# A change to a kernel

A Trainium2 kernel in raw Bass. Each change is traced through the code before it is run; then its result is given, and at the end why.

## The inputs

The reference program's inputs, by name, type and shape:

~~~text
x: float32 [32, 256, 56, 56]
L0_conv_qk_w: float32 [512, 256]
L0_conv_v_w: float32 [256, 256]
~~~

## The kernel

This version passes the check below. Lines that stand in the diff are not repeated here, as marked.

~~~python
import concourse.bass as bass
from concourse import mybir
from contextlib import ExitStack
F32 = mybir.dt.float32
F16 = mybir.dt.float16
ALU = mybir.AluOpType
ACT = mybir.ActivationFunctionType
AX = mybir.AxisListType.X
WS = 7
SIDE = 56
NW = SIDE // WS
PIX = SIDE * SIDE
TOK = WS * WS
SLOT = 64
P = 128
HEADS, DH = 4, 64
# ... lines 17 to 26 stand in the diff
GN_EPS = 1e-5
SCALE = DH ** -0.5
def view(a, offset, dims):
    return bass.AP(a.tensor, a.offset + offset, [list(a.ap[0]), *[list(d) for d in dims]])
def window_attention(nc, x, qk_wt, v_wt, sel, grp, out):
    images = x.shape[0]
    x_d = x.rearrange("b (t p) h w -> b t p (h w)", p=P)
    out_d = out.rearrange("b (t p) h w -> b t p (h w)", p=P)
    ctx = ExitStack()
    with ctx:
        def sb(name, shape, dt):
            return ctx.enter_context(nc.sbuf_tensor(name, shape, dt))
        def pb(name, shape, dt=F32):
            return ctx.enter_context(nc.psum_tensor(name, shape, dt))
        def sem(name):
            return ctx.enter_context(nc.semaphore(name))
        img = sb("img", [P, 2, TILES, PIX], F32)
        xn_hi = sb("xn_hi", [P, 2, TILES, NW * NW * SLOT], F16)
        xn_lo = sb("xn_lo", [P, 2, TILES, NW * NW * SLOT], F16)
        q_hi = sb("q_hi", [P, 2, NW, P], F16)
        q_lo = sb("q_lo", [P, 2, NW, P], F16)
        k_hi = sb("k_hi", [P, 2, PIX], F16)
        k_lo = sb("k_lo", [P, 2, PIX], F16)
        w_f = sb("w_f", [P, TILES, 768], F32)
        w_hi = sb("w_hi", [P, TILES, 768], F16)
        w_lo = sb("w_lo", [P, TILES, 768], F16)
        select = sb("select", [P, TOK], F16)
        group_mean = sb("group_mean", [P, P], F32)
        smax = sb("smax", [P, 2, NW], F32)
        shifted = sb("shifted", [P, 2, GROUP], F32)
        exps = sb("exps", [P, 2, GROUP], F32)
        sums = sb("sums", [P, 2, NW], F32)
        rsum = sb("rsum", [P, 2, NW], F32)
        probs = sb("probs", [P, 2, GROUP], F32)
        p_hi = sb("p_hi", [P, 2, NW, P], F16)
        p_lo = sb("p_lo", [P, 2, NW, P], F16)
        pt = sb("pt", [P, 2, 2, GROUP], F16)
        v_hi = sb("v_hi", [P, 2, NW, P], F16)
        v_lo = sb("v_lo", [P, 2, NW, P], F16)
        o_sb = sb("o_sb", [P, 2, GROUP], F32)
        bn = sb("bn", [P, TILES, NCH, 6], F32)
        mv = sb("mv", [P, 2, TILES], F32)
        dev = sb("dev", [P, 3, TILES], F32)
        gstat = sb("gstat", [P, 2, TILES], F32)
        norm = sb("norm", [P, 2, TILES], F32)
        xt = sb("xt", [P, 2, GROUP], F32)
        ext = sb("ext", [P, 8], F32)
        ext_all = sb("ext_all", [P, 8], F32)
        amax = sb("amax", [P, 2], F32)
        inv_w = sb("inv_w", [P, 2], F32)
        rec_w = sb("rec_w", [P, 2], F32)
        mul_w = sb("mul_w", [P, 2], F32)
        sq_w = sb("sq_w", [P, 1], F32)
        exp_scale = sb("exp_scale", [P, 1], F32)
        v_scale = inv_w[:, 1:2]
        half = sb("half", [P, TILES], F32)
        ps_s = pb("ps_s", [P, 512])
        ps_q = pb("ps_q", [P, 512])
        ps_k = pb("ps_k", [P, 512])
        ps_v = [pb(f"ps_v{i}", [P, 512]) for i in range(2)]
        ps_t = pb("ps_t", [P, 2, 512])
        ps_o = pb("ps_o", [P, 512])
# ... lines 89 to 100 stand in the diff
            sem, ("s_const", "s_zero", "s_zimg", "s_half", "s_ext", "s_all", "s_w", "s_wprep"))
        block = ctx.enter_context(nc.Block())
        class At:
            def __init__(self, it):
                self.it = it
            def step(self, g):
                return self.it * (2 * STEPS) + (AHEAD + g + 1)
            def keys(self, g):
# ... lines 109 to 121 stand in the diff
            return view(a, WS * SIDE * r, [[WS, NW], [SIDE, WS], [1, WS]])
        def tokens(a, dilated, r, w):
            if dilated:
                return view(a, SIDE * r + w, [[NW * SIDE, WS], [NW, WS]])
            return view(a, WS * SIDE * r + WS * w, [[SIDE, WS], [1, WS]])
        def slotted(a, first=0, pitch=SLOT):
            return view(a, first, [[pitch, NW], [1, TOK]])
        def by_window(a):
# ... lines 130 to 149 stand in the diff
                sp.dma_start(img[:, par, t, :], x_d[i, t]).then_inc(s_load[t], 16)
            def store(i, t, par):
                sp.dma_start(out_d[i, t], img[:, par, t, :]).then_inc(s_store[t], 16)
            for t in range(TILES):
                load(0, t, 0)
            sp.wait_ge(s_zimg, 1)
            sp.wait_ge(s_add, AHEAD)
            for t in range(TILES):
                load(1, t, 1)
            def image(at, m, nxt):
                sp.wait_ge(s_add, at.step(m * STEPS + STEPS - 1))
                for t in range(TILES):
                    store(at.it * 2 + m, t, m)
                if nxt is not None:
                    for t in range(TILES):
                        sp.wait_ge(s_store[t], at.it * 32 + 16 * (m + 1))
                        load(nxt, t, m)
            with sp.Fori(0, images // 2 - 1) as it:
                for m in range(2):
                    image(At(it), m, it * 2 + (m + 2))
            image(At(images // 2 - 1), 0, images - 1)
            image(At(images // 2 - 1), 1, None)
            for t in range(TILES):
                sp.wait_ge(s_store[t], 16 * images)
        @block.tensor
        def _(pe):
            mm = nc.tensor.matmul
            def three(o, stat, mov, first, last):
                mm(o, stat[0], mov[0], start=first, stop=False)
                mm(o, stat[0], mov[1], start=False, stop=False)
                return mm(o, stat[1], mov[0], start=False, stop=last)
            def project(bank, dil, r, hp, col):
                for c in range(TILES):
                    w = slice(col + P * hp, col + P * hp + P)
                    mov = [slotted(a[:, dil, c, :], r * NW * SLOT) for a in (xn_hi, xn_lo)]
                    last = three(bank[:, 0:GROUP], (w_hi[:, c, w], w_lo[:, c, w]), mov, c == 0, c == TILES - 1)
# ... lines 186 to 203 stand in the diff
                mm(ps_g[:, 2:4], group_mean[:], dev[:, 2, :], start=True, stop=True).then_inc(s_var, 1)
            def scores(at, g):
                m, dil, r, hp = place(g)
                pe.wait_ge(s_qlo, at.step(g))
                if not dil:
                    pe.wait_ge(s_klo, at.keys(g))
                pe.wait_ge(s_shift, at.step(g - 1))
                for w in range(NW):
                    f = three(ps_s[:, w * TOK:w * TOK + TOK], (q_hi[:, g % 2, w, :], q_lo[:, g % 2, w, :]),
# ... lines 213 to 219 stand in the diff
                        f = mm(ps_t[:, k, w * TOK:w * TOK + TOK], part[:, g % 2, w, :], select[:],
                               start=True, stop=True)
                f.then_inc(s_turn, 1)
            def values(at, g):
                m, dil, r, hp = place(g)
                pe.wait_ge(s_vlo, at.step(g - 2))
                cols = slice(512 + P * hp, 512 + P * hp + P)
                for w in range(0, NW, 2):
                    for c in range(TILES):
                        at_w = slice((r * NW + w) * SLOT, (r * NW + w + 2) * SLOT)
                        f = three(ps_v[g % 2][:, w * DH:w * DH + P], [a[:, dil, c, at_w] for a in (xn_hi, xn_lo)],
                                  (w_hi[:, c, cols], w_lo[:, c, cols]), c == 0, c == TILES - 1)
                f.then_inc(s_v, 1)
            def mix(at, g):
                pe.wait_ge(s_osb, at.step(g - 1))
                pe.wait_ge(s_pt, at.step(g))
                pe.wait_ge(s_vlo, at.step(g))
                for w in range(NW):
                    t = slice(w * TOK, w * TOK + TOK)
# ... lines 239 to 275 stand in the diff
                return nc.scalar.activation(o, i, ACT.Copy)
            def q_part(at, g):
                act.wait_ge(s_q, at.step(g))
                for h in range(2):
                    o = slice(64 * h, 64 * h + 64)
                    f = copy(slotted(q_hi[o, g % 2, 0, :], 64 * h, P), by_window(ps_q[o, 0:GROUP]))
                f.then_inc(s_qhi, 1)
            def k_part(at, g):
# ... lines 284 to 300 stand in the diff
                    o = slice(64 * h, 64 * h + 64)
                    f = copy(slotted(p_hi[o, g % 2, 0, :], 64 * h, P), by_window(probs[o, g % 2, :]))
# ... lines 303 to 313 stand in the diff
                act.wait_ge(s_mix, at.step(g))
                act.wait_ge(s_add, at.step(g - 2))
                nc.scalar.activation(o_sb[:, g % 2, :], ps_o[:, 0:GROUP], ACT.Copy,
                                     scale=v_scale).then_inc(s_osb, 1)
            def v_part(at, g):
                act.wait_ge(s_v, at.step(g))
                for odd in range(2):
                    for h in range(2):
                        src = ps_v[g % 2][64 * odd:64 * odd + 64, :].rearrange("p (j n) -> p j n", n=P)
# ... lines 323 to 343 stand in the diff
            act.dma_start(select[:], sel).then_inc(s_const, 16)
# ... lines 345 to 362 stand in the diff
            def q_part(at, g):
                dve.wait_ge(s_qhi, at.step(g))
                for h in range(2):
                    o = slice(64 * h, 64 * h + 64)
                    f = V.tensor_tensor(slotted(q_lo[o, g % 2, 0, :], 64 * h, P), by_window(ps_q[o, 0:GROUP]),
                                        slotted(q_hi[o, g % 2, 0, :], 64 * h, P), ALU.subtract)
                f.then_inc(s_qlo, 1)
            def k_part(at, g):
                m, dil, r, hp = place(g)
                dve.wait_ge(s_khi, at.keys(g))
                V.tensor_tensor(windows(k_lo[:, hp, :], dil, r), by_row(ps_k[:, 0:GROUP]),
                                windows(k_hi[:, hp, :], dil, r), ALU.subtract).then_inc(s_klo, 1)
            def stats(at, m, t, c):
                if c == 0:
                    dve.wait_ge(s_load[t], at.image(m, 16))
                V.bn_stats(bn[:, t, c, :], img[:, m % 2, t, c * CH:c * CH + CH]).then_inc(s_bn, 1)
            def aggregate(at, m):
                for t in range(TILES):
                    f = V.bn_aggr(mv[:, :, t], bn[:, t, :, :])
                f.then_inc(s_mv, 1)
            def deviation(at, m):
                dve.wait_ge(s_mean, at.image(m))
                V.tensor_tensor(dev[:, 0, :], ps_g[:, 0:2], mv[:, 0, :], ALU.subtract)
                V.tensor_scalar(gstat[:, 0, :], ps_g[:, 0:2], -1.0, None, ALU.mult).then_inc(s_dev1, 1)
                dve.wait_ge(s_dev1, at.image(m))
                V.tensor_tensor(dev[:, 1, :], dev[:, 0, :], dev[:, 0, :], ALU.mult).then_inc(s_dev2, 1)
                dve.wait_ge(s_dev2, at.image(m))
                V.tensor_tensor(dev[:, 2, :], dev[:, 1, :], mv[:, 1, :], ALU.add).then_inc(s_dev, 1)
# ... lines 391 to 416 stand in the diff
                    for h in range(2):
                        src = ps_v[g % 2][64 * odd:64 * odd + 64, :].rearrange("p (j n) -> p j n", n=P)
                        at_h = (slice(64 * h, 64 * h + 64), g % 2, slice(odd, NW, 2), slice(DH * h, DH * h + DH))
# ... lines 420 to 448 stand in the diff
            zeros(xn_hi[:, :, :, :].bitcast(F32))
# ... lines 450 to 455 stand in the diff
                    stats(zero, 0, t, c)
            dve.wait_ge(s_bn, TILES * NCH)
            aggregate(zero, 0)
            deviation(zero, 0)
            group_variance(zero, 0)
            dve.wait_ge(s_w, 32)
            for n, (cols, op) in enumerate((((0, 512), ALU.max), ((0, 512), ALU.min), ((512, 768), ALU.max), ((512, 768), ALU.min))):
                V.tensor_reduce(ext[:, 2 * n:2 * n + 2], w_f[:, :, cols[0]:cols[1]], axis=AX, op=op).then_inc(s_ext, 1)
            dve.wait_ge(s_all, 1)
            V.tensor_reduce(amax[:], ext_all[:].rearrange("p (a b) -> p a b", b=4), axis=AX, op=ALU.max).then_inc(s_ext, 1)
            dve.wait_ge(s_ext, 5)
            V.tensor_scalar(inv_w[:], amax[:], 1e-30, 1.0 / W_TOP, ALU.max, ALU.mult).then_inc(s_ext, 1)
            dve.wait_ge(s_ext, 6)
            V.reciprocal(mul_w[:], inv_w[:]).then_inc(s_ext, 1)
            V.tensor_tensor(sq_w[:], inv_w[:, 0:1], inv_w[:, 0:1], ALU.mult).then_inc(s_ext, 1)
            dve.wait_ge(s_ext, 8)
            V.tensor_scalar(exp_scale[:], sq_w[:], SCALE, None, ALU.mult).then_inc(s_wprep, 1)
            for n, cols in enumerate(((0, 512), (512, 768))):
                V.tensor_scalar(w_f[:, :, cols[0]:cols[1]], w_f[:, :, cols[0]:cols[1]], mul_w[:, n:n + 1], None,
                                ALU.mult).then_inc(s_ext, 1)
            dve.wait_ge(s_ext, 10)
# ... lines 477 to 491 stand in the diff
            def scale_of(at, m):
                pool.wait_ge(s_gstat, at.image(m))
                G.tensor_tensor(out=norm[:, 0, :], in0=gstat[:, 1, :], in1=half[:], op=ALU.pow).then_inc(s_rstd, 1)
                pool.wait_ge(s_rstd, at.image(m))
# ... lines 496 to 502 stand in the diff
                m, dil, r, hp = place(g)
                pool.wait_ge(s_osb, at.step(g))
                pool.wait_ge(s_add, at.step(g - 1))
                acc = windows(img[:, m, hp, :], dil, r)
# ... lines 507 to 526 stand in the diff
            G.memset(q_lo[:, :, :].bitcast(F32), 0.0).then_inc(s_zero, 1)
            G.memset(p_lo[:, :, :, :].bitcast(F32), 0.0).then_inc(s_zero, 1)
            G.memset(v_hi[:, :, :, :].bitcast(F32), 0.0).then_inc(s_zero, 1)
# ... lines 530 to 539 stand in the diff
            pool.wait_ge(s_ext, 4)
# ... lines 541 to 554 stand in the diff
    from concourse.bass_utils import run_bass_kernel_spmd
    sel = np.zeros((P, TOK), np.float16)
    for h in range(2):
        for a in range(WS):
            for b in range(WS):
                sel[SLOT * h + WS * a + b, WS * a + b] = 1
    grp = np.kron(np.eye(P // 8), np.full((8, 8), 0.125)).astype(np.float32)
    nc = bacc.Bacc("TRN2", target_bir_lowering=False, num_devices=1)
    arrays = {
        "x_dram": np.ascontiguousarray(x),
        "qk_wt_dram": np.ascontiguousarray(np.asarray(L0_conv_qk_w).T),
        "v_wt_dram": np.ascontiguousarray(np.asarray(L0_conv_v_w).T),
        "sel_dram": sel,
        "grp_dram": grp,
    }
    args = [nc.dram_tensor(n, a.shape, mybir.dt.from_np(a.dtype), kind="ExternalInput").ap()
            for n, a in arrays.items()]
    out = nc.dram_tensor("out_dram", arrays["x_dram"].shape, F32, kind="ExternalOutput").ap()
    window_attention(nc, *args, out)
    r = run_bass_kernel_spmd(nc, [arrays], core_ids=[0])
    return r.results[0]["out_dram"]
~~~

## The check

Each version is built for the chip and then run in the instruction-level simulator with its race detector on. The run must end, and the outputs must be finite and agree with the reference within bounds. A version can fail by a data race, a semaphore race, a deadlock, NaN or inf, wrong values, a read of memory that it has not written, or a refusal by the build. The simulator fills memory that was never written with NaN and refuses most reads of bytes that still belong to an earlier tile. The race detector takes semaphore waits and drains, with what follows from them, as order. Queue order serves between TensorE's matmuls and transposes, except in the row-tile case below; on another engine it does not order a compute instruction's write after an earlier compute instruction's read, whatever the distance. It also counts as data races, when nothing orders them, two engines on one PSUM bank and 32-partition quadrant, reads included; two matmuls from different row tiles of one tiling mode into one bank and quadrant; and two Pool instructions in which different Q7 cores both read or both write the same 16 partitions, the cores being counted from each operand's start partition. A wait on an engine's compute instruction covers its earlier compute instructions. Most reads of SBUF or PSUM bytes last written under another tensor's name are refused, padding included.

## Change 1, to the kernel above

~~~diff
--- before.py
+++ after.py
@@ -17,10 +17,17 @@
 TILES = 2
 GROUP = NW * TOK
 STEPS = 32
-ZEROS = 11
-LAG_SUM, LAG_PARTS, LAG_TURN, LAG_V, LAG_MIX = 1, 2, 3, 3, 4
-LEAD_Q = 2
-AHEAD = 8
+ZEROS = 14
+LAG_SCORES, LAG_MAX, LAG_SHIFT = 0, 0, 0
+LAG_EXP, LAG_SUM, LAG_DIVIDE = 1, 1, 2
+LAG_P = 3
+LAG_V = 3
+LAG_TURN, LAG_PT = 5, 5
+LAG_MIX, LAG_OSB, LAG_ADD = 6, 5, 6
+LAG_Q, LAG_K = -2, -3
+FIRST = -3
+MOST = 6
+AHEAD = 10
 CH = 448
 NCH = PIX // CH
 W_TOP = 4.0
@@ -89,12 +96,12 @@
         ps_g = ps_k[:, 448:452]
         s_scores, s_max, s_shift, s_exp, s_sum, s_rsum, s_norm = map(
             sem, ("s_scores", "s_max", "s_shift", "s_exp", "s_sum", "s_rsum", "s_norm"))
-        s_phi, s_plo, s_turn, s_pt, s_v, s_vhi, s_vlo, s_mix, s_osb, s_add = map(
-            sem, ("s_phi", "s_plo", "s_turn", "s_pt", "s_v", "s_vhi", "s_vlo", "s_mix", "s_osb", "s_add"))
+        s_phi, s_plo_a, s_plo_b, s_turn, s_pt, s_v, s_vhi, s_vlo, s_mix, s_osb, s_add = map(
+            sem, ("s_phi", "s_plo_a", "s_plo_b", "s_turn", "s_pt", "s_v", "s_vhi", "s_vlo", "s_mix", "s_osb", "s_add"))
         s_q, s_k, s_qhi, s_qlo, s_khi, s_klo = map(sem, ("s_q", "s_k", "s_qhi", "s_qlo", "s_khi", "s_klo"))
         s_bn, s_mv, s_mean, s_dev1, s_dev2, s_dev, s_var, s_gstat, s_rstd, s_nmean = map(
             sem, ("s_bn", "s_mv", "s_mean", "s_dev1", "s_dev2", "s_dev", "s_var", "s_gstat", "s_rstd", "s_nmean"))
-        s_xhi, s_xlo = map(sem, ("s_xhi", "s_xlo"))
+        s_xt, s_xhi, s_xlo = map(sem, ("s_xt", "s_xhi", "s_xlo"))
         s_load = [sem(f"s_load{t}") for t in range(TILES)]
         s_store = [sem(f"s_store{t}") for t in range(TILES)]
         s_const, s_zero, s_zimg, s_half, s_ext, s_all, s_w, s_wprep = map(
@@ -109,13 +116,13 @@
                 return self.it * 32 + (16 * (g // STEPS) + g % STEPS + 1)
             def image(self, m, per=1):
                 return self.it * (2 * per) + (m + 1) * per
-            def chunk(self, m, n, per=1):
-                return self.it * (64 * per) + (32 * m + n + 1) * per
+            def chunk(self, m, n):
+                return self.it * 64 + (32 * m + n + 1)
         def place(g):
             s = g % STEPS
             return (g // STEPS) % 2, s // 16, (s // 2) % 8, s % 2
-        def live(g, last):
-            return last is None or g < last
+        def due(j, span):
+            return span is None or span[0] <= j < span[1]
         def windows(a, dilated, r):
             if dilated:
                 return view(a, SIDE * r, [[1, NW], [NW * SIDE, WS], [NW, WS]])
@@ -130,20 +137,21 @@
             return a.rearrange("p (w t) -> p w t", t=TOK)
         def by_row(a):
             return a.rearrange("p (w a b) -> p w a b", w=NW, b=WS)
-        STATS = {9: [(0, 0), (0, 1), (0, 2)], 10: [(0, 3), (0, 4)], 11: [(0, 5), (0, 6)],
-                 12: [(1, 0), (1, 1), (1, 2)], 13: [(1, 3), (1, 4)], 14: [(1, 5), (1, 6)]}
-        AGGREGATE, MEAN, VARIANCE, NORMAL = 15, 16, 17, 17
-        ORDER = []
-        for n in range(16):
-            ORDER.append((18 + n // 2 if n < 6 else 15 + n, 0, n // 2, n % 2))
-            ORDER.append((21 + n, 1, n // 2, n % 2))
-        ORDER.sort()
+        STATS = {10: [(0, 0), (0, 1), (0, 2)], 11: [(0, 3), (0, 4)], 12: [(0, 5), (0, 6)],
+                 13: [(1, 0), (1, 1), (1, 2)], 14: [(1, 3), (1, 4)], 15: [(1, 5), (1, 6)]}
+        AGGREGATE, MEAN, VARIANCE = 16, 17, 18
+        FIRST_CHUNK, SPREAD = 19, 18.8
+        ORDER = [(int(FIRST_CHUNK + SPREAD * n / 31), n // 16, n % 16 // 2, n % 2) for n in range(32)]
+        assert all(step - LAG_V >= 16 * kind + 2 * r + 1 for step, kind, r, t in ORDER)
+        assert ORDER[31][0] < STEPS + LAG_ADD
         BEFORE = sum(step < STEPS for step, *_ in ORDER)
-        CHUNK_OF = {(kind, r, t): n for n, (_, kind, r, t) in enumerate(ORDER)}
-        def chunks(g):
+        def chunk_of(dil, r):
+            return 16 * dil + 2 * r + 1
+        def chunks(g, first, span):
             s = g % STEPS
-            return [(g // STEPS + (step < STEPS), n, kind, r, t)
-                    for n, (step, kind, r, t) in enumerate(ORDER) if step % STEPS == s]
+            found = [(g // STEPS + (step < STEPS), n, kind, r, t) for n, (step, kind, r, t) in enumerate(ORDER)
+                     if step % STEPS == s and due(g, span)]
+            return found[:1] if first else found[1:]
         @block.sync
         def _(sp):
             def load(i, t, par):
@@ -186,18 +194,19 @@
                 return last
             def project_q(at, g):
                 m, dil, r, hp = place(g)
-                pe.wait_ge(s_xlo, at.chunk(g // STEPS, CHUNK_OF[dil, r, 1]))
+                if dil:
+                    pe.wait_ge(s_xlo, at.chunk(g // STEPS, chunk_of(dil, r)))
                 pe.wait_ge(s_qlo, at.step(g - 1))
                 project(ps_q, dil, r, hp, 0).then_inc(s_q, 1)
             def project_k(at, g, wait=True):
                 m, dil, r, hp = place(g)
+                if hp == 0:
+                    pe.wait_ge(s_xlo, at.chunk(g // STEPS, chunk_of(dil, r)))
                 if wait:
                     pe.wait_ge(s_klo, at.keys(g) - 1)
                 project(ps_k, dil, r, hp, 256).then_inc(s_k, 1)
-            def mean(at, m, first=False):
+            def mean(at, m):
                 pe.wait_ge(s_mv, at.image(m))
-                if not first:
-                    pe.wait_ge(s_klo, at.keys(STEPS * (m - 1) + 15))
                 mm(ps_g[:, 0:2], group_mean[:], mv[:, 0, :], start=True, stop=True).then_inc(s_mean, 1)
             def variance(at, m):
                 pe.wait_ge(s_dev, at.image(m))
@@ -213,7 +222,8 @@
                               [tokens(a[:, hp, :], dil, r, w) for a in (k_hi, k_lo)], True, True)
                 f.then_inc(s_scores, 1)
             def turn(at, g):
-                pe.wait_ge(s_plo, at.step(g))
+                pe.wait_ge(s_plo_a, at.step(g))
+                pe.wait_ge(s_plo_b, at.step(g))
                 pe.wait_ge(s_pt, at.step(g - 1))
                 for k, part in enumerate((p_hi, p_lo)):
                     for w in range(NW):
@@ -239,37 +249,37 @@
                     f = three(ps_o[:, t], (v_hi[:, g % 2, w, :], v_lo[:, g % 2, w, :]),
                               (pt[:, g % 2, 0, t], pt[:, g % 2, 1, t]), True, True)
                 f.then_inc(s_mix, 1)
-            def step(at, g, last=None):
-                if live(g, last):
-                    scores(at, g)
-                    if g % STEPS == MEAN:
-                        mean(at, g // STEPS + 1)
-                    if g % STEPS == VARIANCE:
-                        variance(at, g // STEPS + 1)
-                if live(g - LAG_TURN, last):
+            def step(at, g, span=None):
+                if due(g - LAG_MIX, span):
+                    mix(at, g - LAG_MIX)
+                if due(g - LAG_TURN, span):
                     turn(at, g - LAG_TURN)
-                if live(g, last):
-                    project_q(at, g + LEAD_Q)
-                if live(g - LAG_V, last):
+                if g % STEPS == MEAN and due(g, span):
+                    mean(at, g // STEPS + 1)
+                if g % STEPS == VARIANCE and due(g, span):
+                    variance(at, g // STEPS + 1)
+                if due(g - LAG_V, span):
                     values(at, g - LAG_V)
-                if live(g, last) and not place(g + LEAD_Q)[1]:
-                    project_k(at, g + LEAD_Q)
-                mix(at, g - LAG_MIX)
+                if due(g - LAG_SCORES, span):
+                    scores(at, g - LAG_SCORES)
+                if due(g - LAG_Q, span):
+                    project_q(at, g - LAG_Q)
+                if due(g - LAG_K, span) and not place(g - LAG_K)[1]:
+                    project_k(at, g - LAG_K, g > LAG_K)
             zero = At(0)
             pe.wait_ge(s_const, 32)
-            mean(zero, 0, True)
+            mean(zero, 0)
             variance(zero, 0)
             pe.wait_ge(s_wprep, 3)
             pe.wait_ge(s_zero, ZEROS)
-            for g in range(LEAD_Q):
-                project_q(zero, g)
-                project_k(zero, g, g > 0)
+            for g in range(FIRST, 0):
+                step(zero, g, (0, STEPS))
             pe.wait_ge(s_xlo, BEFORE)
             with pe.Fori(0, images // 2) as it:
                 for g in range(2 * STEPS):
                     step(At(it), g)
-            for g in range(2 * STEPS, 2 * STEPS + LAG_MIX):
-                step(At(images // 2 - 1), g, 2 * STEPS)
+            for g in range(2 * STEPS, 2 * STEPS + MOST):
+                step(At(images // 2 - 1), g, (0, 2 * STEPS))
         @block.scalar
         def _(act):
             def copy(o, i):
@@ -284,17 +294,9 @@
                 m, dil, r, hp = place(g)
                 act.wait_ge(s_k, at.keys(g))
                 copy(windows(k_hi[:, hp, :], dil, r), by_row(ps_k[:, 0:GROUP])).then_inc(s_khi, 1)
-            def x_part(at, m, n, kind, r, t, first=False):
-                if n == 0:
-                    act.wait_ge(s_nmean, at.image(m))
-                if not first or n >= 2:
-                    act.wait_ge(s_xlo, at.chunk(m, n - 2))
-                src, a, b = windows(img[:, m % 2, t, :], kind, r), norm[:, 0, t:t + 1], norm[:, 1, t:t + 1]
-                nc.scalar.activation(by_row(xt[:, n % 2, :]), src, ACT.Identity, scale=a, bias=b).then_inc(s_xhi, 1)
-                if not first:
-                    act.wait_ge(s_v, at.step((m - 1) * STEPS + kind * 16 + 2 * r + 1))
-                o = view(xn_hi[:, kind, t, :], r * NW * SLOT, [[SLOT, NW], [WS, WS], [1, WS]])
-                nc.scalar.activation(o, src, ACT.Identity, scale=a, bias=b).then_inc(s_xhi, 1)
+            def x_part(at, m, n, kind, r, t):
+                act.wait_ge(s_xt, at.chunk(m, n))
+                copy(slotted(xn_hi[:, kind, t, :], r * NW * SLOT), by_window(xt[:, n % 2, :])).then_inc(s_xhi, 1)
             def p_part(at, g):
                 act.wait_ge(s_norm, at.step(g))
                 for h in range(2):
@@ -303,11 +305,9 @@
                 f.then_inc(s_phi, 1)
             def turned(at, g):
                 act.wait_ge(s_turn, at.step(g))
-                act.wait_ge(s_mix, at.step(g - 2))
                 copy(pt[:, g % 2, :, :], ps_t[:, :, 0:GROUP]).then_inc(s_pt, 1)
             def exp(at, g):
                 act.wait_ge(s_shift, at.step(g))
-                act.wait_ge(s_norm, at.step(g - 2))
                 nc.scalar.activation(exps[:, g % 2, :], shifted[:, g % 2, :], ACT.Exp,
                                      scale=exp_scale[:, 0:1]).then_inc(s_exp, 1)
             def mixed(at, g):
@@ -323,21 +323,23 @@
                         f = nc.scalar.activation(v_hi[64 * h:64 * h + 64, g % 2, odd::2, DH * h:DH * h + DH],
                                                  src[:, :, DH * h:DH * h + DH], ACT.Relu)
                 f.then_inc(s_vhi, 1)
-            def step(at, g, last=None):
-                if live(g - LAG_PARTS, last):
-                    p_part(at, g - LAG_PARTS)
-                if live(g - LAG_TURN, last):
-                    turned(at, g - LAG_TURN)
-                if live(g, last):
-                    exp(at, g)
-                mixed(at, g - LAG_MIX)
-                if live(g - LAG_V, last):
+            def step(at, g, span=None):
+                if due(g - LAG_PT, span):
+                    turned(at, g - LAG_PT)
+                if due(g - LAG_P, span):
+                    p_part(at, g - LAG_P)
+                if due(g - LAG_EXP, span):
+                    exp(at, g - LAG_EXP)
+                if due(g - LAG_Q, span):
+                    q_part(at, g - LAG_Q)
+                if due(g - LAG_K, span) and not place(g - LAG_K)[1]:
+                    k_part(at, g - LAG_K)
+                if due(g - LAG_OSB, span):
+                    mixed(at, g - LAG_OSB)
+                if due(g - LAG_V, span):
                     v_part(at, g - LAG_V)
-                if live(g, last):
-                    q_part(at, g + LEAD_Q)
-                    if not place(g + LEAD_Q)[1]:
-                        k_part(at, g + LEAD_Q)
-                    for chunk in chunks(g):
+                for first in (True, False):
+                    for chunk in chunks(g, first, span):
                         x_part(at, *chunk)
             act.dma_start(w_f[:, :, 0:512], qk_wt.rearrange("(t p) n -> p t n", p=P)).then_inc(s_w, 16)
             act.dma_start(w_f[:, :, 512:768], v_wt.rearrange("(t p) n -> p t n", p=P)).then_inc(s_w, 16)
@@ -345,18 +347,16 @@
             act.dma_start(group_mean[:], grp).then_inc(s_const, 16)
             zero = At(0)
             act.wait_ge(s_zero, ZEROS)
-            for n, (step_, kind, r, t) in enumerate(ORDER):
-                if step_ < STEPS:
-                    x_part(zero, 0, n, kind, r, t, True)
-            for g in range(LEAD_Q):
-                q_part(zero, g)
-                k_part(zero, g)
+            for n, (_, kind, r, t) in enumerate(ORDER[:BEFORE]):
+                x_part(zero, 0, n, kind, r, t)
+            for g in range(FIRST, 0):
+                step(zero, g, (0, STEPS))
             act.wait_ge(s_wprep, 3)
             with act.Fori(0, images // 2) as it:
                 for g in range(2 * STEPS):
                     step(At(it), g)
-            for g in range(2 * STEPS, 2 * STEPS + LAG_MIX):
-                step(At(images // 2 - 1), g, 2 * STEPS)
+            for g in range(2 * STEPS, 2 * STEPS + MOST):
+                step(At(images // 2 - 1), g, (0, 2 * STEPS))
         @block.vector
         def _(dve):
             V = nc.vector
@@ -391,26 +391,32 @@
             def group_variance(at, m):
                 dve.wait_ge(s_var, at.image(m))
                 V.tensor_scalar(gstat[:, 1, :], ps_g[:, 2:4], GN_EPS, None, ALU.add).then_inc(s_gstat, 1)
+            def largest(at, g):
+                dve.wait_ge(s_scores, at.step(g))
+                V.tensor_reduce(smax[:, g % 2, :], by_window(ps_s[:, 0:GROUP]), axis=AX, op=ALU.max).then_inc(s_max, 1)
             def shift(at, g):
-                s3 = by_window(ps_s[:, 0:GROUP])
-                dve.wait_ge(s_scores, at.step(g))
-                V.tensor_reduce(smax[:, g % 2, :], s3, axis=AX, op=ALU.max).then_inc(s_max, 1)
                 dve.wait_ge(s_max, at.step(g))
-                V.tensor_tensor(by_window(shifted[:, g % 2, :]), s3,
+                V.tensor_tensor(by_window(shifted[:, g % 2, :]), by_window(ps_s[:, 0:GROUP]),
                                 smax[:, g % 2, :].unsqueeze(2).to_broadcast([P, NW, TOK]),
                                 ALU.subtract).then_inc(s_shift, 1)
             def total(at, g):
                 dve.wait_ge(s_exp, at.step(g))
                 V.tensor_reduce(sums[:, g % 2, :], by_window(exps[:, g % 2, :]), axis=AX, op=ALU.add).then_inc(s_sum, 1)
+            def inverse(at, g):
                 dve.wait_ge(s_sum, at.step(g))
                 V.reciprocal(rsum[:, g % 2, :], sums[:, g % 2, :]).then_inc(s_rsum, 1)
             def p_part(at, g):
+                o = slice(64, P)
                 dve.wait_ge(s_phi, at.step(g))
-                for h in range(2):
-                    o = slice(64 * h, 64 * h + 64)
-                    f = V.tensor_tensor(slotted(p_lo[o, g % 2, 0, :], 64 * h, P), by_window(probs[o, g % 2, :]),
-                                        slotted(p_hi[o, g % 2, 0, :], 64 * h, P), ALU.subtract)
-                f.then_inc(s_plo, 1)
+                V.tensor_tensor(slotted(p_lo[o, g % 2, 0, :], 64, P), by_window(probs[o, g % 2, :]),
+                                slotted(p_hi[o, g % 2, 0, :], 64, P), ALU.subtract).then_inc(s_plo_b, 1)
+            def normed(at, m, n, kind, r, t, first=False):
+                if n == 0:
+                    dve.wait_ge(s_nmean, at.image(m))
+                if not first or n >= 2:
+                    dve.wait_ge(s_xlo, at.chunk(m, n - 2))
+                V.tensor_scalar(by_row(xt[:, n % 2, :]), windows(img[:, m % 2, t, :], kind, r), norm[:, 0, t:t + 1],
+                                norm[:, 1, t:t + 1], ALU.mult, ALU.add).then_inc(s_xt, 1)
             def v_part(at, g):
                 dve.wait_ge(s_vhi, at.step(g))
                 for odd in range(2):
@@ -420,29 +426,39 @@
                         f = V.scalar_tensor_tensor(v_lo[at_h], src[:, :, DH * h:DH * h + DH], 0.0, v_hi[at_h],
                                                    ALU.max, ALU.subtract)
                 f.then_inc(s_vlo, 1)
-            def step(at, g, last=None):
-                if live(g, last):
-                    if g % STEPS == AGGREGATE:
-                        dve.wait_ge(s_bn, at.image(g // STEPS + 1, TILES * NCH))
-                    shift(at, g)
-                if live(g - LAG_SUM, last):
+            def step(at, g, span=None):
+                if g % STEPS == AGGREGATE and due(g, span):
+                    dve.wait_ge(s_bn, at.image(g // STEPS + 1, TILES * NCH))
+                if due(g - LAG_MAX, span):
+                    largest(at, g - LAG_MAX)
+                if due(g - LAG_SUM, span):
                     total(at, g - LAG_SUM)
-                if live(g - LAG_PARTS, last):
-                    p_part(at, g - LAG_PARTS)
-                if live(g - LAG_V, last):
-                    v_part(at, g - LAG_V)
-                if live(g, last):
-                    q_part(at, g + LEAD_Q)
-                    if not place(g + LEAD_Q)[1]:
-                        k_part(at, g + LEAD_Q)
+                if due(g - LAG_SHIFT, span):
+                    shift(at, g - LAG_SHIFT)
+                if due(g, span):
                     for t, c in STATS.get(g % STEPS, ()):
                         stats(at, g // STEPS + 1, t, c)
                     if g % STEPS == AGGREGATE:
                         aggregate(at, g // STEPS + 1)
+                for chunk in chunks(g, True, span):
+                    normed(at, *chunk)
+                if due(g - LAG_Q, span):
+                    q_part(at, g - LAG_Q)
+                if due(g - LAG_P, span):
+                    p_part(at, g - LAG_P)
+                if due(g - LAG_SUM, span):
+                    inverse(at, g - LAG_SUM)
+                if due(g - LAG_K, span) and not place(g - LAG_K)[1]:
+                    k_part(at, g - LAG_K)
+                if due(g, span):
                     if g % STEPS == MEAN:
                         deviation(at, g // STEPS + 1)
                     if g % STEPS == VARIANCE:
                         group_variance(at, g // STEPS + 1)
+                for chunk in chunks(g, False, span):
+                    normed(at, *chunk)
+                if due(g - LAG_V, span):
+                    v_part(at, g - LAG_V)
             def zeros(a):
                 V.memset(a, 0.0).then_inc(s_zero, 1)
             V.memset(img[:, 1, :, :], 0.0).then_inc(s_zimg, 1)
@@ -450,6 +466,9 @@
             zeros(q_hi[:, :, :].bitcast(F32))
             zeros(p_hi[:, :, :, :].bitcast(F32))
             zeros(pt[:, :, :, :].bitcast(F32))
+            zeros(shifted[:, :, :])
+            zeros(rsum[:, :, :])
+            zeros(o_sb[:, :, :])
             zero = At(0)
             for t in range(TILES):
                 for c in range(NCH):
@@ -477,15 +496,16 @@
             V.tensor_copy(w_hi[:], w_f[:]).then_inc(s_wprep, 1)
             dve.wait_ge(s_wprep, 2)
             V.tensor_tensor(w_lo[:], w_f[:], w_hi[:], ALU.subtract).then_inc(s_wprep, 1)
-            for g in range(LEAD_Q):
-                q_part(zero, g)
-                k_part(zero, g)
             dve.wait_ge(s_zero, ZEROS)
+            for n, (_, kind, r, t) in enumerate(ORDER[:BEFORE]):
+                normed(zero, 0, n, kind, r, t, True)
+            for g in range(FIRST, 0):
+                step(zero, g, (0, STEPS))
             with dve.Fori(0, images // 2) as it:
                 for g in range(2 * STEPS):
                     step(At(it), g)
-            for g in range(2 * STEPS, 2 * STEPS + LAG_MIX):
-                step(At(images // 2 - 1), g, 2 * STEPS)
+            for g in range(2 * STEPS, 2 * STEPS + MOST):
+                step(At(images // 2 - 1), g, (0, 2 * STEPS))
         @block.gpsimd
         def _(pool):
             G = nc.gpsimd
@@ -496,7 +516,7 @@
                 G.tensor_tensor(out=norm[:, 1, :], in0=gstat[:, 0, :], in1=norm[:, 0, :],
                                 op=ALU.mult).then_inc(s_nmean, 1)
             def low(at, m, n, kind, r, t):
-                pool.wait_ge(s_xhi, at.chunk(m, n, 2))
+                pool.wait_ge(s_xhi, at.chunk(m, n))
                 G.tensor_tensor(out=slotted(xn_lo[:, kind, t, :], r * NW * SLOT), in0=by_window(xt[:, n % 2, :]),
                                 in1=slotted(xn_hi[:, kind, t, :], r * NW * SLOT), op=ALU.subtract).then_inc(s_xlo, 1)
             def add(at, g):
@@ -507,20 +527,27 @@
                 G.tensor_tensor(out=acc, in0=by_row(o_sb[:, g % 2, :]), in1=acc, op=ALU.add).then_inc(s_add, 1)
             def divide(at, g):
                 pool.wait_ge(s_rsum, at.step(g))
-                pool.wait_ge(s_plo, at.step(g - 2))
+                pool.wait_ge(s_plo_a, at.step(g - 2))
                 G.tensor_tensor(out=by_window(probs[:, g % 2, :]), in0=by_window(exps[:, g % 2, :]),
                                 in1=rsum[:, g % 2, :].unsqueeze(2).to_broadcast([P, NW, TOK]),
                                 op=ALU.mult).then_inc(s_norm, 1)
-            def step(at, g, last=None):
-                todo = chunks(g) if live(g, last) else []
-                if live(g - LAG_SUM, last):
-                    divide(at, g - LAG_SUM)
-                if g % STEPS == LAG_MIX and live(g, last):
-                    pool.wait_ge(s_xhi, at.chunk(g // STEPS, 31, 2))
-                add(at, g - LAG_MIX)
-                for chunk in todo:
+            def p_part(at, g):
+                o = slice(0, 64)
+                pool.wait_ge(s_phi, at.step(g))
+                G.tensor_tensor(out=slotted(p_lo[o, g % 2, 0, :], 0, P), in0=by_window(probs[o, g % 2, :]),
+                                in1=slotted(p_hi[o, g % 2, 0, :], 0, P), op=ALU.subtract).then_inc(s_plo_a, 1)
+            def step(at, g, span=None):
+                if due(g - LAG_DIVIDE, span):
+                    divide(at, g - LAG_DIVIDE)
+                if due(g - LAG_P, span):
+                    p_part(at, g - LAG_P)
+                for chunk in chunks(g, True, span):
                     low(at, *chunk)
-                if g % STEPS == NORMAL and live(g, last):
+                if due(g - LAG_ADD, span):
+                    add(at, g - LAG_ADD)
+                for chunk in chunks(g, False, span):
+                    low(at, *chunk)
+                if g % STEPS == VARIANCE and due(g, span):
                     scale_of(at, g // STEPS + 1)
             G.memset(half[:], -0.5).then_inc(s_half, 1)
             G.memset(xn_lo[:, :, :, :].bitcast(F32), 0.0).then_inc(s_zero, 1)
@@ -530,10 +557,10 @@
             G.memset(v_lo[:, :, :, :].bitcast(F32), 0.0).then_inc(s_zero, 1)
             G.memset(probs[:, :, :], 0.0).then_inc(s_zero, 1)
             G.memset(exps[:, :, :], 1.0).then_inc(s_zero, 1)
-            for lag, stages in ((0, (s_q, s_qhi, s_qlo, s_scores, s_max, s_shift, s_exp)),
-                                (LAG_SUM, (s_sum, s_rsum, s_norm)), (LAG_PARTS, (s_phi, s_plo)),
-                                (LAG_TURN, (s_turn, s_pt)), (LAG_V, (s_v, s_vhi, s_vlo)),
-                                (LAG_MIX, (s_mix, s_osb, s_add))):
+            for lag, stages in ((LAG_SCORES, (s_q, s_qhi, s_qlo, s_scores, s_max, s_shift)),
+                                (LAG_EXP, (s_exp, s_sum, s_rsum)), (LAG_DIVIDE, (s_norm,)),
+                                (LAG_P, (s_phi, s_plo_a, s_plo_b)), (LAG_V, (s_v, s_vhi, s_vlo)), (LAG_TURN, (s_turn, s_pt)),
+                                (LAG_MIX, (s_mix, s_add)), (LAG_OSB, (s_osb,))):
                 for s in stages:
                     pool.sem_inc(s, AHEAD - lag)
             pool.wait_ge(s_half, 1)
@@ -541,14 +568,13 @@
             G.partition_all_reduce(ext_all[:], ext[:], P, bass.bass_isa.ReduceOp.absmax).then_inc(s_all, 1)
             zero = At(0)
             scale_of(zero, 0)
-            for n, (step_, kind, r, t) in enumerate(ORDER):
-                if step_ < STEPS:
-                    low(zero, 0, n, kind, r, t)
+            for n, (_, kind, r, t) in enumerate(ORDER[:BEFORE]):
+                low(zero, 0, n, kind, r, t)
             with pool.Fori(0, images // 2) as it:
                 for g in range(2 * STEPS):
                     step(At(it), g)
-            for g in range(2 * STEPS, 2 * STEPS + LAG_MIX):
-                step(At(images // 2 - 1), g, 2 * STEPS)
+            for g in range(2 * STEPS, 2 * STEPS + MOST):
+                step(At(images // 2 - 1), g, (0, 2 * STEPS))
 def kernel(x, L0_conv_qk_w, L0_conv_v_w):
     import numpy as np
     import concourse.bacc as bacc
~~~

### Trace

1. The diff, in order.
 - Constants: LAG_* and AHEAD=10, ZEROS=14, FIRST=-3, MOST=6.
 - s_plo splits into s_plo_a and s_plo_b; s_xt is new.
 - `chunk` loses `per`; `live` becomes `due`; STATS, MEAN, VARIANCE and ORDER are rescheduled.
 - PE: only the dilated `project_q` keeps its s_xlo wait, and `project_k` gains one for hp 0. `mean` loses its s_klo wait, and `step` is reordered.
 - ACT: `x_part` becomes a copy from xt, losing its s_v wait. `turned` loses s_mix and `exp` loses s_norm.
 - DVE: `largest`, `inverse` and `normed` are split off or new; `p_part` covers partitions 64-127 only. Memsets of shifted, rsum and o_sb are added.
 - Pool: `p_part` covers partitions 0-63, `divide` waits on s_plo_a only, and the s_xhi wait before `add` is gone. The presets change.

2. Counts. DVE zeros xn_hi, q_hi, p_hi, pt, shifted, rsum, o_sb: 7. Pool zeros xn_lo, q_lo, p_lo, v_hi, v_lo, probs, exps: 7. The sum is 14, which equals ZEROS. `step(g)` is 10+g+1 at it=0. s_scores starts at 10 and scores(0) makes 11. s_exp starts at 9 and exp(-1) makes 10. s_norm starts at 8 with divide(-2). s_phi starts at 7 and s_turn at 5 with turn(-5). s_mix and s_add start at 4 with index -6; s_osb starts at 5 with mixed(-5). Each preset fits its first trip.

3. Dummy first trips: do they read unwritten bytes? exp(-1) reads shifted[1], zeroed. divide(-2) needs s_rsum 9, already preset, and reads rsum[0], zeroed, and exps, set to 1.0. mix(-6) reads zeroed v_hi, v_lo and pt; add(-6) reads zeroed o_sb[0] and img[1]. values(-3) reads zeroed dilated xn row 6. Pool's order behind the DVE memsets comes through s_xhi, since ACT waited `s_zero` 14. All are written under their own names.

4. ORDER: step = int(19+18.8n/31). n=0 gives 19, n=21 gives 31, n=22 gives 32, n=31 gives 37. BEFORE is 22. Both asserts hold: n=31 has 37-3=34 ≥ 31 and 37 < 38; n=17 has 29-3=26 ≥ 17. At most two chunks fall in one step, and `found[:1]` and `found[1:]` cover them all.

5. Can `x_part` overwrite xn_hi while PE still reads the previous image? At step s, ACT first runs `v_part(s-3)`, which waits s_v(s-3). The assert makes that at least the row's last values step, and the projections of that row are earlier on PE. xn_lo follows through s_xhi. Closed.

6. xt and img. `normed(n)` waits s_xlo(n-2), which covers the ACT copy and Pool's read of xt[n%2]. Without the s_xhi wait, can `add` overwrite pixels that `normed` still reads? Chunk 31 is handled at g=5 by `low`, which waits s_xhi behind s_xt. add(0) of that image is at Pool g=6. During g=0..5 the adds belong to the other parity. The guard is now the schedule itself.

7. `project_q` without an s_xlo wait: project_k(j) with hp 0 waits for chunk 2r+1 and runs one PE step before project_q(j). In the prologue that is k(0), then q(0) and k(1), then q(1) and k(2). hp 1 follows on the same queue. Closed.

8. k rows written three steps ahead: at step 29, k_part(32) writes hp 0 rows 0-6, while scores(30) with hp 0 is still to come. That one has r=7, dilated, and reads from offset 392 up: rows 7, 15, ..., 55. Rows 0-6 occupy 0..391, so they are disjoint. k_part(34), writing rows 7-13, waits s_k from PE step 31, after scores(30). k_part(33) on hp 1 meets scores(31) at row 7 and above, also disjoint. Closed, narrowly.

9. ps_g shares ps_k's bank. The last k_part before `mean` is at step 12. `mean` at 17 waits s_mv from the aggregate at DVE step 16, which covers the earlier klo. Projection of k resumes at PE step 29, and group_variance reads at 18; scores(29) waits for a q_lo from DVE step 27. No two engines meet in the bank.

10. Removed waits on ACT. `turned(j)` runs at step j+5, and mixed(j-1) at step j+4 already waited s_mix(j-1), past mix(j-2). `exp(j)` runs at step j+1 after p_part(j-2), which waits s_norm(j-2), covering both readers of exps. p_part(j) at step j+3 follows turned(j-2), so turn(j-2) has finished with p_hi and p_lo.

11. v_hi: v_part(j) at ACT step j+3 writes a slot that mix(j-2) reads at PE step j+4. Is that a race? In the same ACT step, `mixed(at, g - LAG_OSB)` is mixed(j-2) and waits s_mix(j-2) before v_part. Ordered, at the price of ACT step g waiting for the head of PE step g+1.

12. probs: divide(j) waits s_plo_a(j-2), which covers only Pool's half. DVE reads probs[64:128] in p_part(j-2) at DVE step j+1. In that step `p_part` stands before `inverse(j)`, and divide waits s_rsum(j), which covers the earlier DVE instruction. ACT's read is behind s_phi. Closed. Pool's p_part keeps partitions 0-63 in every operand, so no two Q7 cores cross.

13. DVE write-after-read. shift(j) follows total(j-1), which waits s_exp(j-1), past exp(j-2). total(j) waits exp(j), hence norm(j-2), hence inverse(j-2)'s read of sums; rsum is covered the same way. For smax, scores(j) waits shift(j-1).

14. Deadlock with the ACT/PE twist. ACT g waits for mix(g-5) in PE g+1. That needs PE g finished, pt(g-5) from the head of ACT g, vlo(g-5) from DVE g-2, and osb(g-6) from ACT g-1. PE g needs qlo(g+1) and klo from DVE g-1, shift(g-1), and turn's p_lo parts of g-5 from step g-2. None needs the tail of ACT g. DVE g waits exp(g-1), at ACT g before `mixed`, and scores(g). `normed` waits lows from earlier Pool steps. The statistics chain has aggregate 16, mean 17, deviation 17, variance 18, scale 18, first chunk 19. No cycle. The extra dummy load `image(..., 0, images - 1)` feeds the last stats.

15. Tail and legality. g=64..69 with span (0,64) drains mix and add 58..63 and osb 59..63, totals matching s_add. SP's `wait_ge(s_add, AHEAD)` is met by adds -6..-1. The new `tensor_scalar` has one SBUF tensor input and two fp32 [P,1] scalars. The Trainium skill says two such scalars must share a dtype, and these do. Pool touches no PSUM. Presets precede the prologue projections, because project_k waits s_xlo from Pool.

16. Weighing: every removed wait has a replacement from the new order. The riskiest new access is v_part writing v_hi two slots ahead of mix, closed by `mixed` standing before it; next is divide over DVE's half of probs, closed by `inverse` after `p_part`. No fault was found, so a pass is expected.

Verdict before the run: it passes the check (chance of passing: 85 in 100).

### Result

The version passed the check.

## Why change 1 passed

A near version failed with a data race:

~~~text
RaceCondition: Serialization hazard (Pool instruction with Q7 core 4 reading SBUF partitions 64-79 then Pool instruction with Q7 core 0 reading SBUF partitions 64-79): the earlier instruction is Pool instruction #40 and engine Pool is only synchronized with Pool instructions through #39 when the current instruction issues; two Q7 cores both reading, or both writing, the same 16 SBUF partitions at the same time can corrupt data and hang the Pool engine (seen on trn2 hardware). Make the Pool engine wait for the earlier instruction's completion before it issues the current one.
Earlier instruction:
[cut]
~~~

From that version to this one (the hunks that bear on the fault; 15 others are left out):

~~~diff
--- before.py
+++ after.py
@@ -225,5 +223,6 @@
                 f.then_inc(s_scores, 1)
             def turn(at, g):
-                pe.wait_ge(s_plo, at.step(g))
+                pe.wait_ge(s_plo_a, at.step(g))
+                pe.wait_ge(s_plo_b, at.step(g))
                 pe.wait_ge(s_pt, at.step(g - 1))
                 for k, part in enumerate((p_hi, p_lo)):
@@ -407,4 +406,9 @@
                 dve.wait_ge(s_sum, at.step(g))
                 V.reciprocal(rsum[:, g % 2, :], sums[:, g % 2, :]).then_inc(s_rsum, 1)
+            def p_part(at, g):
+                o = slice(64, P)
+                dve.wait_ge(s_phi, at.step(g))
+                V.tensor_tensor(slotted(p_lo[o, g % 2, 0, :], 64, P), by_window(probs[o, g % 2, :]),
+                                slotted(p_hi[o, g % 2, 0, :], 64, P), ALU.subtract).then_inc(s_plo_b, 1)
             def normed(at, m, n, kind, r, t, first=False):
                 if n == 0:
@@ -440,12 +441,14 @@
                     if g % STEPS == AGGREGATE:
                         aggregate(at, g // STEPS + 1)
-                for chunk in chunks(g, 0, span):
+                for chunk in chunks(g, True, span):
                     normed(at, *chunk)
                 if due(g - LAG_Q, span):
                     q_part(at, g - LAG_Q)
+                if due(g - LAG_P, span):
+                    p_part(at, g - LAG_P)
                 if due(g - LAG_SUM, span):
                     inverse(at, g - LAG_SUM)
-                if due(g - LAG_KPARTS, span) and not place(g - LAG_KPARTS)[1]:
-                    k_part(at, g - LAG_KPARTS)
+                if due(g - LAG_K, span) and not place(g - LAG_K)[1]:
+                    k_part(at, g - LAG_K)
                 if due(g, span):
                     if g % STEPS == MEAN:
@@ -529,14 +528,13 @@
             def divide(at, g):
                 pool.wait_ge(s_rsum, at.step(g))
+                pool.wait_ge(s_plo_a, at.step(g - 2))
                 G.tensor_tensor(out=by_window(probs[:, g % 2, :]), in0=by_window(exps[:, g % 2, :]),
                                 in1=rsum[:, g % 2, :].unsqueeze(2).to_broadcast([P, NW, TOK]),
                                 op=ALU.mult).then_inc(s_norm, 1)
             def p_part(at, g):
+                o = slice(0, 64)
                 pool.wait_ge(s_phi, at.step(g))
-                for h in range(2):
-                    o = slice(64 * h, 64 * h + 64)
-                    f = G.tensor_tensor(out=slotted(p_lo[o, g % 2, 0, :], 64 * h, P), in0=by_window(probs[o, g % 2, :]),
-                                        in1=slotted(p_hi[o, g % 2, 0, :], 64 * h, P), op=ALU.subtract)
-                f.then_inc(s_plo, 1)
+                G.tensor_tensor(out=slotted(p_lo[o, g % 2, 0, :], 0, P), in0=by_window(probs[o, g % 2, :]),
+                                in1=slotted(p_hi[o, g % 2, 0, :], 0, P), op=ALU.subtract).then_inc(s_plo_a, 1)
             def step(at, g, span=None):
                 if due(g - LAG_DIVIDE, span):
~~~

The likeliest break is on Pool, where `divide(g - 2)` runs directly before `p_part(g - 3)`. `divide` covers all 128 partitions from start 0, so core 4 reads partitions 64-79. The `s_phi` wait for step g-3 reaches no divide later than that of g-3, so it does not order the divide just issued.

The near version's Pool `p_part` looped `for h in range(2)` with `o = slice(64 * h, 64 * h + 64)`. Its h=1 operands start at partition 64, so core 0 reads 64-79. The message names exactly that core pair, with Pool synchronised only through #39 while the earlier instruction is #40. It cuts the earlier instruction; `divide` is the likely one.

Here `o = slice(0, 64)` keeps Pool's operands at start 0, so each 16-partition group is read by the same core as in `divide`, `low` and `add`. DVE takes `slice(64, P)`. The rule is the message's; the cores are counted from the operand's start partition.

The split opens a new risk: `divide` overwriting DVE's half of `probs`. `wait_ge(s_plo_a, at.step(g - 2))` covers only Pool's half. DVE's `p_part(j-2)` stands before `inverse(j)`, and `divide(j)` waits on `s_rsum`. `turn` waits on both `s_plo_a` and `s_plo_b`.

On a chip. No chip run of this version is shown, and a pass in the simulator leaves that open.

The trace in hindsight. Step 12 decided it: it closed both sides of the split, Pool's operands staying on partitions 0-63 and DVE's read of `probs` standing before `inverse`. It did not spell out that a start at partition 64 would have shifted the core count. The pass settles, for the simulator, the doubts on the schedule-only guards in steps 6 and 8 and on the ACT/PE dependence in steps 11 and 14. None of these rested on a left-out line.

To carry over. When work on a partition half moves to Pool, check each operand's start partition against neighbouring Pool instructions that no wait orders. When the work is then split across two engines, check that the next overwrite waits for both halves.
